# A change to a kernel

A Trainium2 kernel in Tile for eight cores. Each change is traced through the code before it is run; then its result is given, and at the end why.

## The inputs

From the reference program:

~~~python
kernel_name = 'mk_flamingo_gated_d1_seqx_r2_9a48d0'
~~~

The reference program's inputs, by name, type and shape, before any split over the cores:

~~~text
x: bfloat16 [16, 224, 512]
ctx_1024: bfloat16 [16, 750, 512]
g_xattn: bfloat16 [1]
g_ffn: bfloat16 [1]
L0_ffn_gate_w: bfloat16 [512, 8]
L0_ffn_w1: bfloat16 [8, 512, 256]
L0_ffn_w2: bfloat16 [8, 256, 512]
L0_ffn_w3: bfloat16 [8, 512, 256]
~~~

## The kernel

This version passes the check below.

~~~python
import numpy as np
import concourse.bass as bass
from concourse import mybir
from concourse.masks import make_identity
from concourse.libnrt import (
    PhysicalAddress,
    get_dma_mask_from_physical,
    logical_to_physical_core_id,
)
BF = mybir.dt.bfloat16
F32 = mybir.dt.float32
U32 = mybir.dt.uint32
U16 = mybir.dt.uint16
I32 = mybir.dt.int32
F16 = mybir.dt.float16
AX = mybir.AxisListType
AF = mybir.ActivationFunctionType
OP = mybir.AluOpType
EPS = 1e-5
TP = 112
NT = 4
D = 512
S = 750
SP = 125
SJ = 6
NE = 8
H = 256
CAP = 64
HALF = 4 * CAP
NIDX = 228
WARM = 8
def input_shard_spec():
    c = ("core_a", "core_b", "hbm")
    return {"x": (c, None, None), "ctx_1024": (c, None, None)}
def send_to_rank0(tc, cc, dst_of, src, sem):
    for arm in tc.SwitchCoreId([mybir.EngineType.Pool], n=256):
        rank = arm.logical % 8
        if rank == 0:
            cc.wait_entry_barrier(synchronizes=[dst_of(0)])
            cc.wait_inc(sem, 4 * 16 - 16 + 4 * 8, acquire=[dst_of(r) for r in range(8)])
            continue
        me = int(arm) % 128
        target = logical_to_physical_core_id(
            arm.logical - rank, arm.node_id_4, trn_type="TRN2"
        )
        pa = PhysicalAddress.from_phys(target, node_id=arm.node_id_4)
        cc.remote_dma(
            dst_of(rank),
            src,
            remote_sem=sem,
            pid=pa.pnc,
            routing_id=pa.rid,
            dma_engine_mask=get_dma_mask_from_physical(me, target),
        )
def kernel(tc, ins, outs):
    nc = tc.nc
    x, ctx = ins["x"], ins["ctx_1024"]
    gx, gf, gw = ins["g_xattn"], ins["g_ffn"], ins["L0_ffn_gate_w"]
    w1, w2, w3 = ins["L0_ffn_w1"], ins["L0_ffn_w2"], ins["L0_ffn_w3"]
    out = outs[0]
    pid = nc.sync.partition_id()
    with (
        tc.sbuf_pool(name="big", bufs=1) as big,
        tc.sbuf_pool(name="work", bufs=3) as work,
        tc.sbuf_pool(name="small", bufs=4) as small,
        tc.psum_pool(name="psA", bufs=2) as psA,
        tc.psum_pool(name="psB", bufs=2) as psB,
        tc.psum_pool(name="psC", bufs=2) as psC,
        tc.psum_pool(name="psD", bufs=1) as psD,
        tc.psum_pool(name="psO", bufs=1) as psO,
    ):
        x_sb = big.tile([TP, 2, 2, D], BF, name="x_sb")
        ctx_sb = big.tile([SP, 2, SJ, D], BF, name="ctx_sb")
        w13_sb = big.tile([128, NE, 2, 4, H], BF, name="w13_sb")
        w2_sb = big.tile([128, NE, 2, D], BF, name="w2_sb")
        gw_sb = big.tile([128, 4, NE], BF, name="gw_sb")
        g_in = big.tile([128, 2], BF, name="g_in")
        tg = big.tile([128, 2], F32, name="tg")
        recv = big.tile([TP, NT, 8, D], BF, name="recv")
        x1 = big.tile([TP, NT, D], F32, name="x1")
        x2 = big.tile([TP, NT, D], BF, name="x2")
        xnT = big.tile([128, 4, NT, TP], BF, name="xnT")
        ctxT = big.tile([128, 2, SJ, 4, SP], BF, name="ctxT")
        sel = big.tile([TP, NT, NE, CAP], BF, name="sel")
        aT = big.tile([SP, 2, SJ, 2, TP], BF, name="aT")
        x2T = big.tile([128, NT, 4, TP], BF, name="x2T")
        scale = big.tile([TP, NT, NE], F32, name="scale")
        rank = big.tile([TP, NT, NE], F32, name="rank")
        yT = [big.tile([128, 4, 2 * HALF + 1], BF, name=f"yT{i}") for i in range(NT)]
        idx = big.tile([128, NT, 2, 16], U16, name="idx")
        flag = big.tile([1, NT], F32, name="flag")
        junk = big.tile([128, 2], F32, name="junk")
        selT = big.tile([128, 2, TP], BF, name="selT")
        yn = big.tile([128, 2, D], BF, name="yn")
        dummy = big.tile([128, D], BF, name="dummy")
        flagi = big.tile([1, 1], I32, name="flagi")
        ident = big.tile([128, 128], BF, name="ident")
        mhalf = big.tile([128, 2], F32, name="mhalf")
        iota8 = big.tile([TP, NE], F32, name="iota8")
        iotac = big.tile([TP, CAP], BF, name="iotac")
        ubase = big.tile([TP, 2, 4], F32, name="ubase")
        upper = big.tile([TP, TP], BF, name="upper")
        ones = big.tile([TP, TP], BF, name="ones")
        wrapi = big.tile([TP, 8, 16], I32, name="wrapi")
        wrapA = big.tile([TP, 128], F16, name="wrapA")
        wrapB = big.tile([TP, 7], F32, name="wrapB")
        nc.sync.dma_start(out=x_sb[:, 0], in_=x[0].rearrange("(p c) d -> p c d", c=2))
        cv = [ctx[b].rearrange("(p j) d -> p j d", j=SJ) for b in range(2)]
        nc.sync.dma_start(out=ctx_sb[:, 0, 0:2], in_=cv[0][:, 0:2])
        nc.sync.dma_start(out=ctx_sb[:, 0, 2:6], in_=cv[0][:, 2:6])
        nc.sync.dma_start(out=x_sb[:, 1], in_=x[1].rearrange("(p c) d -> p c d", c=2))
        nc.sync.dma_start(out=ctx_sb[:, 1], in_=cv[1])
        nc.scalar.dma_start(out=g_in[:, 0:1], in_=gx[:].to_broadcast((128, 1)))
        nc.scalar.dma_start(out=g_in[:, 1:2], in_=gf[:].to_broadcast((128, 1)))
        nc.scalar.dma_start(out=gw_sb[:], in_=gw[:, :].rearrange("(c p) e -> p c e", c=4))
        for e in range(NE):
            nc.sync.dma_start(out=w13_sb[:, e, 0], in_=w1[e].rearrange("(c p) h -> p c h", c=4))
            nc.sync.dma_start(out=w13_sb[:, e, 1], in_=w3[e].rearrange("(c p) h -> p c h", c=4))
            nc.sync.dma_start(out=w2_sb[:, e], in_=w2[e].rearrange("(c p) d -> p c d", c=2))
        def x_stats(b):
            st = small.tile([TP, 2, 6], F32, name="st2")
            mv = small.tile([TP, 2, 2], F32, name="mv2")
            ve = small.tile([TP, 2], F32, name="ve2")
            rs = small.tile([TP, 2], F32, name="rs2")
            for c in range(2):
                nc.vector.bn_stats(st[:, c], x_sb[:, b, c])
            for c in range(2):
                nc.vector.bn_aggr(mv[:, c], st[:, c])
            nc.vector.tensor_scalar_add(ve[:], mv[:, :, 1], EPS)
            nc.gpsimd.tensor_tensor(rs[:], ve[:], mhalf[:TP], OP.pow)
            return mv, rs
        def x_norm(b, c, mv, rs):
            xn = work.tile([TP, D], BF, name="xn")
            nc.vector.tensor_scalar(
                xn[:], x_sb[:, b, c], mv[:, c, 0:1], rs[:, c : c + 1], OP.subtract, OP.mult
            )
            return xn
        def x_trans(xn):
            pt = psC.tile([128, 4, TP], BF, name="pc")
            for k in range(4):
                nc.tensor.transpose(pt[:, k], xn[:, k * 128 : (k + 1) * 128], ident[:TP, :TP])
            return pt
        def x_evac(b, c, pt):
            nc.vector.tensor_copy(xnT[:, :, 2 * b + c], pt[:])
        def ctx_t(b, j, evac=None):
            pool, tag = (psB, "pb") if j in (2, 3) else (psA, "pa")
            pc = pool.tile([128, 4, 128], BF, name=tag)
            for k in range(4):
                nc.tensor.transpose(
                    pc[:, k, :SP], ctx_sb[:, b, j, k * 128 : (k + 1) * 128], ident[:SP, :SP]
                )
            if evac is None:
                evac = nc.scalar.copy
            evac(ctxT[:, b, j], pc[:, :, :SP])
        def attn_h(b, j2):
            ph = psB.tile([SP, 2, 2 * TP], F32, name="pb")
            for jj in range(2):
                for k in range(4):
                    nc.tensor.matmul(
                        ph[:, jj],
                        lhsT=ctxT[:, b, 2 * j2 + jj, k],
                        rhs=xnT[:, k, 2 * b : 2 * b + 2],
                        start=(k == 0),
                        stop=(k == 3),
                    )
            nc.scalar.activation(
                aT[:, b, 2 * j2 : 2 * j2 + 2].rearrange("p j c t -> p (j c t)"),
                ph[:].rearrange("p j t -> p (j t)"),
                AF.Gelu_apprx_tanh,
            )
        def attn_y(b, c):
            py = psC.tile([TP, D], F32, name="pc")
            for j in range(SJ):
                nc.tensor.matmul(
                    py[:],
                    lhsT=aT[:, b, j, c],
                    rhs=ctx_sb[:, b, j],
                    start=(j == 0),
                    stop=(j == SJ - 1),
                )
            return py
        def attn_x1(i, py):
            b, c = divmod(i, 2)
            nc.vector.scalar_tensor_tensor(
                x1[:, i], py[:], tg[:TP, 0:1], x_sb[:, b, c], OP.mult, OP.add
            )
        class Route:
            def __init__(self, i):
                self.i = i
                self.pool, self.tag = (psO, "po") if i == 1 else (psD, "pd")
            def stats(self):
                i = self.i
                st = small.tile([TP, 6], F32, name="st")
                mv = small.tile([TP, 2], F32, name="mv")
                ve = small.tile([TP, 1], F32, name="ve")
                rs = small.tile([TP, 1], F32, name="rs")
                nc.vector.bn_stats(st[:], x1[:, i])
                nc.vector.bn_aggr(mv[:], st[:])
                nc.vector.tensor_scalar_add(ve[:], mv[:, 1:2], EPS)
                nc.gpsimd.tensor_tensor(rs[:], ve[:], mhalf[:TP, 0:1], OP.pow)
                self.mv, self.rs = mv, rs
            def norm(self):
                i = self.i
                nc.vector.tensor_scalar(
                    x2[:, i], x1[:, i], self.mv[:, 0:1], self.rs[:], OP.subtract, OP.mult
                )
            def trans(self):
                i = self.i
                pt = self.pool.tile([128, 4, TP], BF, name=self.tag)
                for k in range(4):
                    nc.tensor.transpose(
                        pt[:, k], x2[:, i, k * 128 : (k + 1) * 128], ident[:TP, :TP]
                    )
                nc.scalar.copy(x2T[:, i], pt[:])
            def logits(self):
                i = self.i
                pl = self.pool.tile([TP, NE], F32, name=self.tag)
                for k in range(4):
                    nc.tensor.matmul(
                        pl[:], lhsT=x2T[:, i, k], rhs=gw_sb[:, k], start=(k == 0), stop=(k == 3)
                    )
                mx = small.tile([TP, 8], F32, name="mx")
                nm = small.tile([TP, 1], F32, name="nm")
                ix = small.tile([TP, 8], U32, name="ix")
                ixf = small.tile([TP, 2], F32, name="ixf")
                th = small.tile([TP, NE], F32, name="th")
                oh = small.tile([TP, 2, NE], F32, name="oh")
                mask = small.tile([TP, NE], BF, name="mask")
                nc.vector.max(mx[:], pl[:])
                nc.vector.tensor_scalar_mul(nm[:], mx[:, 0:1], -0.5)
                nc.vector.max_index(ix[:], mx[:], pl[:])
                nc.scalar.activation(th[:], pl[:], AF.Tanh, bias=nm[:], scale=0.5)
                nc.vector.tensor_copy(ixf[:], ix[:, 0:2])
                nc.vector.tensor_tensor(
                    oh[:],
                    iota8[:].unsqueeze(1).to_broadcast((TP, 2, NE)),
                    ixf[:].unsqueeze(2).to_broadcast((TP, 2, NE)),
                    OP.is_equal,
                )
                nc.vector.tensor_tensor(mask[:], oh[:, 0], oh[:, 1], OP.add)
                self.th, self.oh, self.mask = th, oh, mask
            def ranks(self):
                i, th, mask = self.i, self.th, self.mask
                pr = self.pool.tile([TP, 2, NE], F32, name=self.tag)
                nc.tensor.matmul(pr[:, 0], lhsT=upper[:], rhs=mask[:], start=True, stop=True)
                nc.tensor.matmul(pr[:, 1], lhsT=ones[:], rhs=mask[:], start=True, stop=True)
                den = small.tile([TP, NE], F32, name="den")
                ex = small.tile([TP, NE], F32, name="ex")
                sm = small.tile([TP, 1], F32, name="sm")
                rsm = small.tile([TP, 1], F32, name="rsm")
                nc.vector.tensor_scalar(den[:], th[:], -1.0, 1.0, OP.mult, OP.add)
                nc.vector.reciprocal(den[:], den[:])
                nc.vector.scalar_tensor_tensor(ex[:], th[:], 1.0, den[:], OP.add, OP.mult)
                nc.vector.tensor_reduce(sm[:], ex[:], AX.X, OP.add)
                nc.vector.reciprocal(rsm[:], sm[:])
                nc.vector.scalar_tensor_tensor(
                    scale[:, i], ex[:], rsm[:, 0:1], mask[:], OP.mult, OP.mult
                )
                nc.vector.tensor_copy(rank[:, i], pr[:, 0])
                nc.vector.tensor_reduce(flag[:, i : i + 1], pr[0:1, 1], AX.X, OP.max)
            def onehot(self, es, eng=None):
                i = self.i
                for e in es:
                    (eng or nc.vector).tensor_scalar(
                        sel[:, i, e], iotac[:], rank[:, i, e : e + 1], scale[:, i, e : e + 1],
                        OP.is_equal, OP.mult,
                    )
            def places(self):
                i, oh = self.i, self.oh
                u = small.tile([TP, NE], F32, name="u")
                q = small.tile([TP, NE], F32, name="q")
                w = small.tile([TP, 2, NE], F32, name="w")
                pos = small.tile([TP, 2], F32, name="pos")
                bp = small.tile([TP, 2, 7], F16, name="bp")
                nc.vector.tensor_tensor(
                    u[:], rank[:, i], ubase[:].rearrange("p a b -> p (a b)"), OP.add
                )
                nc.vector.scalar_tensor_tensor(
                    q[:], rank[:, i], float(CAP), u[:], OP.is_lt, OP.mult
                )
                nc.vector.tensor_tensor(
                    w[:], oh[:], q[:].unsqueeze(1).to_broadcast((TP, 2, NE)), OP.mult
                )
                nc.vector.tensor_reduce(pos[:], w[:], AX.X, OP.add)
                nc.vector.tensor_tensor(
                    bp[:],
                    wrapB[:].unsqueeze(1).to_broadcast((TP, 2, 7)),
                    pos[:].unsqueeze(2).to_broadcast((TP, 2, 7)),
                    OP.mult,
                )
                self.bp = bp
            def index(self):
                i = self.i
                pi = psO.tile([128, 14], F32, name="po")
                nc.tensor.matmul(
                    pi[:], lhsT=wrapA[:], rhs=self.bp[:].rearrange("p a b -> p (a b)"),
                    start=True, stop=True,
                )
                if i < NT - 1:
                    nc.vector.tensor_scalar_add(idx[:, i, 0, 0:14], pi[:], float(HALF))
                else:
                    nc.vector.tensor_scalar(
                        idx[:, i, 0, 0:14], pi[:], 0.0, float(HALF), OP.min, OP.add
                    )
                    nc.vector.tensor_scalar_max(idx[:, i, 1, 0:14], pi[:], 0.0)
        def gather(i, e2):
            pg = psA.tile([128, 4, 2, CAP], F32, name="pa")
            for k in range(4):
                nc.tensor.matmul(
                    pg[:, k], lhsT=x2[:, i, k * 128 : (k + 1) * 128], rhs=sel[:, i, 2 * e2 : 2 * e2 + 2], start=True, stop=True
                )
            xs = work.tile([128, 4, 2, CAP], BF, name="xs")
            nc.scalar.copy(xs[:], pg[:])
            return xs
        def hidden(i, e2, xs):
            ph = psB.tile([128, 2, 2, 2, CAP], F32, name="pb")
            for j in range(2):
                for w in range(2):
                    for m in range(2):
                        for k in range(4):
                            nc.tensor.matmul(
                                ph[:, w, j, m],
                                lhsT=w13_sb[:, 2 * e2 + j, w, k, m * 128 : (m + 1) * 128],
                                rhs=xs[:, k, j],
                                start=(k == 0),
                                stop=(k == 3),
                            )
            sl = work.tile([128, 2, 2, CAP], BF, name="sl")
            g = work.tile([128, 2, 2, CAP], BF, name="g")
            nc.scalar.activation(sl[:], ph[:, 0], AF.Silu)
            nc.vector.tensor_tensor(g[:], ph[:, 1], sl[:], OP.mult)
            return g
        def down(i, e2, g):
            py = psC.tile([128, 4, 2, CAP], F32, name="pc")
            for j in range(2):
                for k in range(4):
                    for m in range(2):
                        nc.tensor.matmul(
                            py[:, k, j],
                            lhsT=w2_sb[:, 2 * e2 + j, m, k * 128 : (k + 1) * 128],
                            rhs=g[:, j, m],
                            start=(m == 0),
                            stop=(m == 1),
                        )
            o0 = 2 * e2 * CAP + (1 if e2 >= 2 else 0)
            dst = yT[i][:, :, o0 : o0 + 2 * CAP].rearrange("p k (j n) -> p k j n", j=2)
            nc.scalar.copy(dst, py[:])
        def collect(i, lo, hi, h):
            ga = work.tile([128, 4, NIDX, 1], BF, name="ga")
            for k in range(4):
                nc.gpsimd.indirect_copy(
                    ga[:, k], yT[i][:, k, lo:hi], idx[:, i, h, 0:15], i_know_this_is_slow=True
                )
            return ga
        def merge(i, ga, last):
            po = psO.tile([TP, D], F32, name="po")
            for k in range(4):
                for r in range(2):
                    nc.tensor.matmul(
                        po[:, k * 128 : (k + 1) * 128],
                        lhsT=ga[:, k, r * TP : (r + 1) * TP, 0],
                        rhs=ident[:],
                        start=(r == 0),
                        stop=(r == 1),
                    )
            dst = recv[:, i, 0] if last else x1[:, i]
            nc.vector.scalar_tensor_tensor(
                dst, po[:], tg[:TP, 1:2], x1[:, i], OP.mult, OP.add
            )
        def deliver(i, lo=0, hi=D, sem=None):
            b, c = divmod(i, 2)
            send_to_rank0(
                tc, cc, lambda r: recv[:, i, r, lo:hi], recv[:, i, 0, lo:hi],
                cc.sems[i if sem is None else sem],
            )
            nc.sync.dma_start(
                out=ov[b, c][:, :, lo:hi], in_=recv[:, i, :, lo:hi], cond=(pid == 0)
            )
        def overflow_ffn():
            so = big.tile([TP, NT, NE], F32, name="so")
            nc.vector.scalar_tensor_tensor(
                so[:], rank[:], float(CAP), scale[:], OP.is_ge, OP.mult
            )
            with tc.For_i(0, NT, 1) as t, tc.For_i(0, NE, 1) as e:
                s1 = small.tile([TP, 1], F32, name="s1")
                nc.vector.tensor_copy(
                    s1[:], so[:, bass.ds(t, 1), bass.ds(e, 1)].rearrange("p a b -> p (a b)")
                )
                pf = psB.tile([TP, 2, H], F32, name="pb")
                for k in range(4):
                    nc.tensor.matmul(
                        pf[:],
                        lhsT=x2T[:, bass.ds(t, 1), k].rearrange("p a n -> p (a n)"),
                        rhs=w13_sb[:, bass.ds(e, 1), :, k].rearrange("p a w h -> p (a w) h"),
                        start=(k == 0),
                        stop=(k == 3),
                    )
                sl = work.tile([TP, H], BF, name="osl")
                g = work.tile([TP, H], BF, name="og")
                nc.scalar.activation(sl[:], pf[:, 0], AF.Silu, scale=s1[:])
                nc.vector.scalar_tensor_tensor(
                    g[:], pf[:, 1], s1[:], sl[:], OP.mult, OP.mult
                )
                pg = psA.tile([128, 2, TP], BF, name="pa")
                for k in range(2):
                    nc.tensor.transpose(pg[:, k], g[:, k * 128 : (k + 1) * 128], ident[:TP, :TP])
                gT = work.tile([128, 2, TP], BF, name="ogT")
                nc.vector.tensor_copy(gT[:], pg[:])
                po = psD.tile([TP, D], F32, name="pd")
                for k in range(2):
                    nc.tensor.matmul(
                        po[:],
                        lhsT=gT[:, k],
                        rhs=w2_sb[:, bass.ds(e, 1), k].rearrange("p a d -> p (a d)"),
                        start=(k == 0),
                        stop=(k == 1),
                    )
                xa = x1[:, bass.ds(t, 1)].rearrange("p a d -> p (a d)")
                nc.vector.scalar_tensor_tensor(
                    xa, po[:], tg[:TP, 1:2], xa, OP.mult, OP.add
                )
        crowd = {}
        def count():
            crowd["n"] = nc.values_load(flagi[0:1, 0:1], min_val=0, max_val=TP)
        def overflow():
            with tc.If(crowd["n"] > CAP, preferred_fallthrough_block=True):
                overflow_ffn()
        def sel_trans(i, h):
            e0 = HALF // CAP + 2 * h
            pt = psD.tile([128, TP], BF, name="pd")
            nc.tensor.transpose(
                pt[:], sel[:, i, e0 : e0 + 2].rearrange("p j n -> p (j n)"), ident[:TP, :TP]
            )
            nc.vector.tensor_scalar(selT[:, h], pt[:], 0.0, None, OP.is_gt)
        def down_rows(i, h, g):
            pn = psC.tile([128, D], F32, name="pc")
            for j in range(2):
                for m in range(2):
                    nc.tensor.matmul(
                        pn[j * CAP : (j + 1) * CAP],
                        lhsT=g[:, j, m],
                        rhs=w2_sb[:, 4 + 2 * h + j, m],
                        start=(m == 0),
                        stop=(m == 1),
                    )
            nc.vector.tensor_copy(yn[:, h, 0 : D // 2], pn[:, 0 : D // 2])
            nc.scalar.copy(yn[:, h, D // 2 :], pn[:, D // 2 :])
        def scatter(i):
            po = psO.tile([TP, D], F32, name="po")
            for q in range(2):
                sl = slice(q * (D // 2), (q + 1) * (D // 2))
                for h in range(2):
                    nc.tensor.matmul(
                        po[:, sl], lhsT=selT[:, h], rhs=yn[:, h, sl], start=(h == 0), stop=(h == 1)
                    )
            for q in range(2):
                sl = slice(q * (D // 2), (q + 1) * (D // 2))
                nc.vector.scalar_tensor_tensor(
                    recv[:, i, 0, sl], po[:, sl], tg[:TP, 1:2], x1[:, i, sl], OP.mult, OP.add
                )
                deliver(i, sl.start, sl.stop, i + q)
        ET = mybir.EngineType
        R = [Route(i) for i in range(NT)]
        with tc.manual_schedule(engines={ET.PE, ET.Activation, ET.DVE, ET.Pool}):
            nc.vector.memset(dummy[:], 0.0)
            nc.vector.memset(mhalf[:], -0.5)
            nc.vector.memset(ones[:], 1.0)
            make_identity(nc, ident[:])
            nc.scalar.activation(junk[:], mhalf[:], AF.Gelu_apprx_tanh)
            pw = psO.tile([128, D], F32, name="po")
            def warm(n):
                for _ in range(n):
                    nc.tensor.matmul(
                        pw[:], lhsT=dummy[:, :128], rhs=dummy[:], start=True, stop=True
                    )
            warm(WARM)
            nc.vector.memset(wrapB[:], 1.0)
            nc.vector.memset(idx[:], 0)
            for i in range(NT):
                nc.vector.memset(yT[i][:, :, HALF : HALF + 1], 0.0)
            imp = dict(allow_small_or_imprecise_dtypes=True)
            nc.gpsimd.iota(iota8[:], pattern=[[1, NE]], base=0, channel_multiplier=0, **imp)
            nc.gpsimd.iota(iotac[:], pattern=[[1, CAP]], base=0, channel_multiplier=0, **imp)
            nc.gpsimd.iota(
                ubase[:], pattern=[[HALF + 1, 2], [CAP, 4]], base=-HALF, channel_multiplier=0, **imp
            )
            nc.gpsimd.iota(wrapi[:], pattern=[[0, 8], [1, 16]], base=TP, channel_multiplier=-1, **imp)
            nc.gpsimd.affine_select(
                out=upper[:], in_=ones[:], pattern=[[1, TP]], compare_op=OP.is_gt,
                fill=0.0, base=0, channel_multiplier=-1,
            )
            nc.gpsimd.affine_select(
                out=wrapB[:], in_=wrapB[:], pattern=[[-16, 7]], compare_op=OP.is_ge,
                fill=0.0, base=0, channel_multiplier=1,
            )
            nc.gpsimd.affine_select(
                out=wrapB[:], in_=wrapB[:], pattern=[[16, 7]], compare_op=OP.is_ge,
                fill=0.0, base=15, channel_multiplier=-1,
            )
            nc.vector.tensor_scalar(wrapi[:], wrapi[:], 15, None, OP.bitwise_and)
            nc.vector.tensor_scalar(
                wrapA[:], wrapi[:].rearrange("p a b -> p (a b)"), 0.0, None, OP.is_equal
            )
            vcopy = nc.vector.tensor_copy
            st0 = x_stats(0)
            ctx_t(0, 0)
            ctx_t(0, 1, vcopy)
            ctx_t(0, 2)
            warm(2)
            xn0 = x_norm(0, 0, *st0)
            xn1 = x_norm(0, 1, *st0)
            pt0 = x_trans(xn0)
            x_evac(0, 0, pt0)
            ctx_t(0, 3)
            pt1 = x_trans(xn1)
            x_evac(0, 1, pt1)
            ctx_t(0, 4)
            ctx_t(0, 5, vcopy)
            st1 = x_stats(1)
            for j2 in range(3):
                attn_h(0, j2)
            nc.scalar.activation(tg[:], g_in[:], AF.Tanh)
            xn2 = x_norm(1, 0, *st1)
            xn3 = x_norm(1, 1, *st1)
            pt2 = x_trans(xn2)
            x_evac(1, 0, pt2)
            pt3 = x_trans(xn3)
            x_evac(1, 1, pt3)
        with tc.manual_schedule(engines={ET.PE, ET.Activation, ET.Pool}):
            ctx_t(1, 0)
            ctx_t(1, 1)
            py0 = attn_y(0, 0)
            attn_x1(0, py0)
            R[0].stats()
            py1 = attn_y(0, 1)
            attn_x1(1, py1)
            R[1].stats()
            ctx_t(1, 2)
            ctx_t(1, 3)
            R[0].norm()
            ctx_t(1, 4)
            ctx_t(1, 5, vcopy)
            R[1].norm()
            attn_h(1, 0)
            R[0].trans()
            attn_h(1, 1)
            R[1].trans()
            R[0].logits()
            attn_h(1, 2)
            R[1].logits()
            R[0].ranks()
            nc.scalar.activation(junk[:], mhalf[:], AF.Silu)
            R[0].onehot((0, 1, 2, 4, 6))
            R[0].onehot((3, 5, 7), nc.gpsimd)
            py2 = attn_y(1, 0)
            R[1].ranks()
            attn_x1(2, py2)
            py3 = attn_y(1, 1)
            attn_x1(3, py3)
            R[0].places()
        with (
            tc.collective(
                replica_groups=[list(range(8))], shared_outs=[recv[:]], sems=NT + 1
            ) as cc,
            tc.manual_schedule(engines={ET.PE, ET.Activation, ET.Pool}),
        ):
            ov = out.rearrange("(r b) (p c) d -> b c p r d", b=2, c=2)
            steps = [(i, e2) for i in range(NT) for e2 in range(NE // 2)]
            ns = len(steps)
            ga = {}
            pre, post = {}, {}
            def at(d, n, *fs):
                d.setdefault(n, []).extend(fs)
            even, odd = range(0, 8, 2), range(1, 8, 2)
            at(post, 0, lambda: R[1].onehot((0, 2, 3, 4, 6)))
            at(post, 0, lambda: R[1].onehot((1, 5, 7), nc.gpsimd), R[2].stats)
            at(post, 1, R[2].norm, R[1].places)
            at(post, 2, R[3].stats)
            at(pre, 3, R[2].trans)
            at(post, 3, R[0].index, R[2].logits, R[3].norm)
            at(post, 4, R[2].ranks)
            at(post, 4, lambda: R[2].onehot(even), lambda: R[2].onehot(odd, nc.gpsimd))
            at(pre, 5, R[3].trans)
            at(post, 5, R[3].logits, R[2].places)
            at(post, 6, R[3].ranks, lambda: R[3].onehot(even))
            at(post, 6, lambda: nc.vector.tensor_reduce(flagi[:], flag[:], AX.X, OP.max))
            at(post, 7, count)
            at(post, 8, overflow)
            at(post, 7, R[1].index)
            at(post, 8, lambda: R[3].onehot(odd, nc.gpsimd), R[3].places)
            at(post, 10, lambda: sel_trans(3, 0), lambda: sel_trans(3, 1))
            at(post, 11, R[2].index)
            at(post, 12, R[3].index)
            def get(i, *a):
                def f():
                    ga[i, a[2]] = collect(i, *a)
                return f
            for i in range(NT - 1):
                at(post, 4 * i + 4, get(i, 0, 2 * HALF + 1, 0))
                at(post, 4 * i + 7 + (2 if i == 0 else 0), lambda i=i: merge(i, ga[i, 0], True), lambda i=i: deliver(i))
            at(post, 14, get(3, 0, HALF + 1, 0))
            at(post, 15, lambda: merge(3, ga[3, 0], False))
            at(post, 16, lambda: scatter(3))
            xs_q, g_q = {}, {}
            xs_q[0] = gather(*steps[0])
            for n in range(ns + 1):
                if n + 1 < ns:
                    xs_q[n + 1] = gather(*steps[n + 1])
                for f in pre.get(n, []):
                    f()
                if n < ns:
                    g_q[n] = hidden(*steps[n], xs_q.pop(n))
                if n >= ns - 1:
                    down_rows(3, n - ns + 1, g_q.pop(n - 1))
                elif n >= 1:
                    down(*steps[n - 1], g_q.pop(n - 1))
                for f in post.get(n, []):
                    f()
~~~

## The check

Each version is built for the chip and then run in the instruction-level simulator with its race detector on. The run must end, and the outputs must be finite and agree with the reference within bounds. A version can fail by a data race, a semaphore race, a deadlock, NaN or inf, wrong values, a read of memory that it has not written, or a refusal by the build. The simulator fills memory that was never written with NaN and refuses most reads of bytes that still belong to an earlier tile. Tile gives a tile its slot at its first write; tiles of one tag take their slots in the order in which the code first writes them, while other ready work may be reordered; a deadlock over slots is found when the kernel is built.

## Change 1, to the kernel above

~~~diff
--- before.py
+++ after.py
@@ -25,7 +25,7 @@
 SJ = 6
 NE = 8
 H = 256
-CAP = 64
+CAP = 32
 HALF = 4 * CAP
 NIDX = 228
 WARM = 8
~~~

### Trace

1. The diff has one hunk: `CAP = 64` becomes `CAP = 32`. Through `HALF = 4 * CAP`, HALF goes from 256 to 128. Touched, among others: `sel`, `yT`, `iotac`, `ubase`, `idx` values, the `pa`/`pb`/`pc` tiles of `gather`/`hidden`/`down`, the threshold in `places`, `overflow`, `overflow_ffn`, and `sel_trans`, `down_rows`, `collect`. `NIDX = 228` and every literal 128 stay.

2. Sizes: `sel` is [112, 4, 8, 32], `yT[i]` is [128, 4, 257], `iotac` is [112, 32]. All shrink, so no space sum is needed.

3. Index arithmetic: does the zero column still fit? The `ubase` iota gives -128, -96, -64, -32 for experts 0 to 3 and 1, 33, 65, 97 for experts 4 to 7. Adding rank 0..31 and HALF = 128 gives 0..127 and 129..256. The memset zeroes column 128. `down` writes o0 = 0, 64, 129, 193, each 64 wide, ending at 257. A rank of 32 or more makes `q` zero, hence index 128, the zero column. The scheme is consistent.

4. `collect`: `idx[:, i, h, 0:15]` carries up to 240 indices for 228 outputs, a count set by 2 * TP and not by CAP. For tile 3, `yT[3][:, k, 0:129]` with min(pi, 0) + 128 stays within 0..128. This closes.

5. `gather` at step 0: `pg[:, k]` is [128, 2, 32] and the moving `sel[:, 0, 0:2]` is [112, 2, 32], 64 columns. The bank use is 4*2*32*4 = 1024 bytes. `hidden` writes ph[:, w, j, m] of 32 columns from `xs[:, k, j]` of 32; the middle step (1, 2) and the last (3, 3) have the same shapes. Legal.

6. Overflow: are tokens past 32 lost? 112 tokens with two experts each make 224 assignments over 8 experts, 28 on average, so a count above 32 is plausible. `tc.If(crowd["n"] > CAP` then runs `overflow_ffn`, whose `so` keeps scale where rank >= 32, and adds to `x1`. It is issued at post 8, before the merge of tile 0 at post 9. The value path holds.

7. `sel_trans`, at post 10 with i = 3: `e0 = HALF // CAP + 2 * h` is 4, then 6, as intended. `pt = psD.tile([128, TP], BF, name="pd")` keeps 128 rows. The input `sel[:, i, e0 : e0 + 2].rearrange("p j n -> p (j n)")` is [112, 2*32] = [112, 64]. A transpose computes in.T against the identity, so the result is [64, 112]. The call passes `pt[:]`, which is [128, 112]. Before, 2*64 = 128 matched. Now the output names 128 partitions while the stationary operand has 64 columns, so the operands do not describe one matmul.

8. Could the mismatch go through the build? The Trainium skill's TensorE page gives a matmul as lhsT.T @ rhs, so 64 stationary columns yield 64 output partitions, and no instruction can fill the 128 named. A builder's operand check on output shape is where this stops. Were it let through, `nc.vector.tensor_scalar(selT[:, h], pt[:], ...)` would read rows 64..127 of `pt`, which this transpose does not write.

9. `down_rows` at n = 15 and 16: `pn[j * CAP : (j + 1) * CAP]` is rows 0..31 and 32..63, with `lhsT=g[:, j, m]` of 32 columns. Starts 0 and 32 are legal column tiles. Yet `nc.vector.tensor_copy(yn[:, h, 0 : D // 2], pn[:, 0 : D // 2])` reads all 128 rows, and no matmul of this tile writes rows 64..127. That is a second fault, a read of unwritten PSUM, but only if a kernel is built.

10. `scatter` contracts 128 rows of `selT` and `yn`, those rows included.

11. Ranking: the shape mismatch in `sel_trans` is met while the kernel is being constructed, on every schedule and without data; the unwritten reads of steps 8 and 9 come only in a run. The forecast is a refusal by the build at the transpose into `pt[:]`, with an unwritten read as the fallback.

Verdict before the run: the build refuses it (chance of passing: 2 in 100).

### Result

The version was refused by the build.

~~~text
AssertionError: matmul output partition dimension mismatch: expected 64 (lhsT free dimension), but got 128
~~~

## Trying a fix

Step 7 found it: 64 is the stationary operand's free size, `2 * CAP` in `sel_trans`, and 128 is the row count of `pt[:]`. The repair must size `pt` by `2 * CAP`, and likewise `selT`, `pn` and `yn`, which closes step 9's unwritten rows and keeps the contraction in `scatter` matched.

~~~diff
--- before.py
+++ after.py
@@ -91,6 +91,6 @@
         flag = big.tile([1, NT], F32, name="flag")
         junk = big.tile([128, 2], F32, name="junk")
-        selT = big.tile([128, 2, TP], BF, name="selT")
-        yn = big.tile([128, 2, D], BF, name="yn")
+        selT = big.tile([2 * CAP, 2, TP], BF, name="selT")
+        yn = big.tile([2 * CAP, 2, D], BF, name="yn")
         dummy = big.tile([128, D], BF, name="dummy")
         flagi = big.tile([1, 1], I32, name="flagi")
@@ -428,5 +428,5 @@
         def sel_trans(i, h):
             e0 = HALF // CAP + 2 * h
-            pt = psD.tile([128, TP], BF, name="pd")
+            pt = psD.tile([2 * CAP, TP], BF, name="pd")
             nc.tensor.transpose(
                 pt[:], sel[:, i, e0 : e0 + 2].rearrange("p j n -> p (j n)"), ident[:TP, :TP]
@@ -434,5 +434,5 @@
             nc.vector.tensor_scalar(selT[:, h], pt[:], 0.0, None, OP.is_gt)
         def down_rows(i, h, g):
-            pn = psC.tile([128, D], F32, name="pc")
+            pn = psC.tile([2 * CAP, D], F32, name="pc")
             for j in range(2):
                 for m in range(2):
~~~

All four tiles now have 64 rows: the transpose fills `pt`, two 32-row outputs fill `pn`, and `scatter` contracts 64 written rows. No space total grows. The new risk is the overflow path: with 28 assignments per expert on average, a count above 32 is likely, so `overflow_ffn` probably runs with real work. Its scaling matches the gathered path and it precedes every merge, so a pass is likely. Chance of passing: 83 in 100.

The patched version passed the check.

The run confirms that the four 64-row tiles together pass the check; the patched version was not run on a chip. It does not show whether `overflow_ffn` ran, nor that each resized tile was needed, as no hunk was tested alone. The patch cures the fault for the check, adds no order and keeps all of `CAP = 32`. Slicing the four 128-row tiles to `2 * CAP` at each use would be another place to mend, so "The repair must size `pt`" in the try is too strong.

## Why change 1 failed

The deciding rule is that, without `perf_mode=DoubleRow`, a matmul's output partitions equal the free width of its stationary operand. It follows from lhsT.T @ rhs on the Trainium skill's TensorE page, and a transpose obeys it because its input stands where lhsT stands. Before the change two blocks of 64 columns filled the literal 128 rows exactly, so the literals in `sel_trans` and `down_rows` never had to follow `CAP`.

On a chip. The build refuses this version, so no program exists and nothing reaches a chip.

The trace in hindsight. Step 7 decided it, and step 8 rightly placed the refusal at the builder's operand check.

Step 4 is false where it calls the 228 outputs "a count set by 2 * TP": 2 * 112 is 224, and 228 is the literal `NIDX`. Its conclusion that `CAP` does not enter that count stands.

The result settles that the builder checks the output partitions. The unwritten rows 64..127 of `pn` and `pt` in steps 8 to 10 were not run. The patched version does not have them: two 32-row blocks fill the 64 rows of `pn`, and the transpose fills the 64 rows of `pt`.

To carry over. When a capacity constant is changed, recompute every stationary operand whose free width is a multiple of it, and compare that width with output tiles whose partition count is a literal such as 128.
